# A change to a kernel

A Trainium2 kernel in raw Bass. Each change is traced through the code before it is run; then its result is given, and at the end why.

## The inputs

The reference program's inputs, by name, type and shape:

~~~text
dense_ctx: float32 [1024, 16]
ids: int32 [1024, 32]
tbl_0: float32 [12500, 16]
tbl_1: float32 [1250, 16]
tbl_2: float32 [12500, 16]
tbl_3: float32 [125000, 16]
tbl_4: float32 [12500, 16]
tbl_5: float32 [1250, 16]
tbl_6: float32 [1250, 16]
tbl_7: float32 [1000, 16]
tbl_8: float32 [1000, 16]
tbl_9: float32 [1250, 16]
tbl_10: float32 [12500, 16]
tbl_11: float32 [12500, 16]
tbl_12: float32 [125000, 16]
tbl_13: float32 [125000, 16]
tbl_14: float32 [1250, 16]
tbl_15: float32 [12500, 16]
tbl_16: float32 [12500, 16]
tbl_17: float32 [125000, 16]
tbl_18: float32 [1250, 16]
tbl_19: float32 [1000, 16]
tbl_20: float32 [1000, 16]
tbl_21: float32 [125000, 16]
tbl_22: float32 [125000, 16]
tbl_23: float32 [125000, 16]
tbl_24: float32 [125000, 16]
tbl_25: float32 [1000, 16]
tbl_26: float32 [12500, 16]
tbl_27: float32 [125000, 16]
tbl_28: float32 [12500, 16]
tbl_29: float32 [1250, 16]
tbl_30: float32 [125000, 16]
tbl_31: float32 [1000, 16]
W_top1: float32 [208, 512]
b_top1: float32 [512]
W_top2: float32 [512, 256]
b_top2: float32 [256]
W_top3: float32 [256, 1]
L0_rec_W0: float32 [32, 32, 64]
L0_rec_W1: float32 [32, 64, 64]
L0_rec_W2: float32 [32, 64, 64]
~~~

## The kernel

This version passes the check below.

~~~python
from contextlib import ExitStack
import concourse.bass as bass
from concourse import mybir
F32 = mybir.dt.float32
F32R = mybir.dt.float32r
I32 = mybir.dt.int32
ALU = mybir.AluOpType
ACT = mybir.ActivationFunctionType
AX_X = mybir.AxisListType.X
P = 128
BATCH = 1024
FIELDS = 32
DIM = 16
MAPS = 64
DENSE = 16
HID1, HID2 = 512, 256
ROWS = [12500, 1250, 12500, 125000, 12500, 1250, 1250, 1000, 1000, 1250, 12500, 12500, 125000, 125000, 1250,
        12500, 12500, 125000, 1250, 1000, 1000, 125000, 125000, 125000, 125000, 1000, 12500, 125000, 12500,
        1250, 125000, 1000]
COLS = BATCH * DIM
HALF = 512
PAIR = 2 * HALF
STEPS = COLS // PAIR
STEP_B = BATCH // STEPS
HALF_B = STEP_B // 2
QUART = P // FIELDS
GATHERS = STEP_B // QUART
GROUP = 2
TILES = FIELDS * MAPS // P
POOL_TILES = 3
GROUPS = -(-(TILES - POOL_TILES) // GROUP)
TWICE = 4
TWICE_GROUPS = TWICE // GROUP
GROUP_TILES = [range(GROUP * g, min(GROUP * (g + 1), TILES - POOL_TILES)) for g in range(GROUPS)]
POOL_RANGE = range(TILES - POOL_TILES, TILES)
SHIFT_TILES = 4
SHIFT_GROUPS = SHIFT_TILES // GROUP
SHIFT_RANGES = [range(GROUP * g, GROUP * (g + 1)) for g in range(SHIFT_GROUPS)]
LOW_BEFORE = 3
SHIFT_BEHIND = 5
X0_BEFORE = 2
POOL_BEFORE = 5
EARLY_GATHERS = 11
FIRST_GATHERS = 8
BEFORE_SQUARES = 10
FIRST_BANKS = 4
BANKS = 2 * SHIFT_TILES
RING = 4
PER_STEP = 2 * GROUPS + SHIFT_GROUPS
X0_LOADS = 16 * QUART
def first(s):
    return isinstance(s, int) and s == 0
def cin_tower_kernel(nc, table, ids, id_offset, dense_t, w0_a, w0_b, w0_sq, w1, w2, shifts,
                     wt1_a, wt1_b, bt1, wt2, bt2, wt3, x0_rows, x0_parts, out):
    with ExitStack() as ctx:
        def sb(name, shape, dt=F32):
            return ctx.enter_context(nc.sbuf_tensor(name, shape, dt))
        def bank(name):
            return ctx.enter_context(nc.psum_tensor(name, [P, HALF], F32))
        def sem(name):
            return ctx.enter_context(nc.semaphore(name))
        ids_sb = sb("ids_sb", [P, BATCH // QUART], I32)
        off_sb = sb("off_sb", [P, GATHERS], I32)
        row_first = sb("row_first", [P, 3, GATHERS], I32)
        row_sb = sb("row_sb", [P, 2, GATHERS], I32)
        emb = sb("emb", [P, 2, GATHERS * DIM])
        emb_hi = sb("emb_hi", [P, 2, GATHERS * DIM], F32R)
        emb_lo = sb("emb_lo", [P, 2, GATHERS * DIM], F32R)
        shifts_sb = sb("shifts_sb", [2 * FIELDS, SHIFT_TILES, P], F32R)
        x0hl = sb("x0hl", [2 * FIELDS, PAIR], F32R)
        w0s_sb = sb("w0s_sb", [P, SHIFT_TILES, MAPS])
        wsq_sb = sb("wsq_sb", [P, MAPS])
        w1_sb = sb("w1_sb", [P, TILES, MAPS])
        w2_sb = sb("w2_sb", [P, TILES, MAPS])
        x0x4 = sb("x0x4", [P, PAIR])
        x0sh = sb("x0sh", [P, SHIFT_TILES, PAIR])
        x0bc = sb("x0bc", [P, TILES + TWICE + POOL_TILES, PAIR])
        prod = sb("prod", [P, RING, GROUP, PAIR])
        squares = sb("squares", [P, PAIR])
        pool_prod = sb("pool_prod", [P, POOL_TILES, PAIR])
        shifts_in = pool_prod[0:2 * FIELDS, 0, 0:SHIFT_TILES * P].rearrange("p (t c) -> p t c", c=P)
        w0a_sb = pool_prod[:, 1, 0:SHIFT_TILES * MAPS].rearrange("p (t k) -> p t k", k=MAPS)
        w0b_sb = pool_prod[:, 1, SHIFT_TILES * MAPS:2 * SHIFT_TILES * MAPS].rearrange("p (t k) -> p t k", k=MAPS)
        wsq_in = pool_prod[:, 2, 0:MAPS]
        x1_sb = sb("x1_sb", [P, 2, HALF])
        x2_sb = sb("x2_sb", [P, 2, HALF])
        relu = sb("relu", [P, 3, HALF])
        z = sb("z", [P, 3, STEPS * HALF_B])
        zt_a = x0bc[:, 3, :]
        zt_b = x0bc[0:MAPS + DENSE, 0, :]
        wt1a_sb = x0bc[:, 1, 0:HID1]
        wt1b_sb = x0bc[0:MAPS + DENSE, 1, HID1:2 * HID1]
        wt2_sb = x0bc[:, 2, :].rearrange("p (k n) -> p k n", n=HID2)
        wt3_sb = sb("wt3_sb", [P, HID2 // P])
        bt1_sb = sb("bt1_sb", [P, HID1 // P])
        bt2_sb = sb("bt2_sb", [P, HID2 // P])
        h1 = x0bc[:, 5:7, :].rearrange("p a (b n) -> p (a b) n", b=2)
        h2 = x0bc[:, 7:8, :].rearrange("p a (b n) -> p (a b) n", b=2)
        y_sb = x0bc[0:1, 4, :]
        y0_ps, y1_ps, y2_ps = bank("y0_ps"), bank("y1_ps"), bank("y2_ps")
        shift_ps = bank("shift_ps")
        x1_ps = ctx.enter_context(nc.psum_tensor("x1_ps", [P, 2, HALF], F32))
        x2_ps = ctx.enter_context(nc.psum_tensor("x2_ps", [P, 2, HALF], F32))
        mlp_ps = [x1_ps[:, 0, :], x1_ps[:, 1, :], x2_ps[:, 0, :], x2_ps[:, 1, :]]
        ids_in = sem("ids_in")
        weights_in = sem("weights_in")
        mlp_in = sem("mlp_in")
        gathered = [sem(f"gathered{i}") for i in range(2)]
        scratch_out = [sem(f"scratch_out{i}") for i in range(2)]
        x0_in = sem("x0_in")
        x0hl_in = sem("x0hl_in")
        high_done = sem("high_done")
        low_done = sem("low_done")
        shifted = sem("shifted")
        shift_copied = sem("shift_copied")
        bc_in = [sem(f"bc_in{g}") for g in range(GROUPS)]
        bc_pool_in = sem("bc_pool_in")
        w0_ready = sem("w0_ready")
        products = sem("products")
        products_used = sem("products_used")
        pool_products = sem("pool_products")
        pool_products_used = sem("pool_products_used")
        x0_placed = sem("x0_placed")
        squared = sem("squared")
        squares_used = sem("squares_used")
        relu_done = [sem(f"relu{l}_done") for l in range(3)]
        spread_done = [sem(f"spread{l}_done") for l in range(2)]
        copied = [sem(f"copied{l}") for l in range(2)]
        summed = [sem(f"summed{l}") for l in range(3)]
        zt_ready = sem("zt_ready")
        mlp_mm = sem("mlp_mm")
        mlp_act = sem("mlp_act")
        stored = sem("stored")
        def layer0_end(s):
            return SHIFT_GROUPS if first(s) else s * PER_STEP - (GROUPS - SHIFT_GROUPS)
        def layer1_end(s):
            return PER_STEP * s + SHIFT_GROUPS + GROUPS
        def layer2_end(s, last=False):
            return PER_STEP * s + SHIFT_GROUPS + PER_STEP - (SHIFT_GROUPS if last else 0)
        def place(turn, t):
            if turn == 1 and t < TWICE:
                return TILES + t
            if turn == 1 and t >= POOL_RANGE[0]:
                return TILES + TWICE + t - POOL_RANGE[0]
            return t
        assert PER_STEP % RING == 0
        def slot0(s):
            return 0 if first(s) else (SHIFT_GROUPS + GROUPS) % RING
        SLOT1 = SHIFT_GROUPS % RING
        def slot2(last=False):
            return (SHIFT_GROUPS + GROUPS + (0 if last else SHIFT_GROUPS)) % RING
        def shift_bank(s, k):
            return [shift_ps[:], y1_ps[:], y2_ps[:], x2_ps[:, 0, :]][k % FIRST_BANKS] if first(s) else shift_ps[:]
        block = ctx.enter_context(nc.Block())
        def cols(s):
            return bass.ds(s * PAIR, PAIR)
        @block.sync
        def _(sp):
            sp.dma_start(ids_sb[:], ids).then_inc(ids_in, 16)
            sp.dma_start(off_sb[:], id_offset).then_inc(ids_in, 16)
            for dst, src in ((w0a_sb, w0_a), (w0b_sb, w0_b), (wsq_in, w0_sq), (w1_sb[:], w1), (w2_sb[:], w2),
                             (shifts_in, shifts)):
                sp.dma_start(dst, src).then_inc(weights_in, 16)
            def store_scratch(s, turn):
                sp.wait_ge(low_done, s + 1)
                for rows, part in ((x0_rows[:, cols(s)], emb[:]), (x0_parts[0:FIELDS, cols(s)], emb_hi[:]),
                                   (x0_parts[FIELDS:2 * FIELDS, cols(s)], emb_lo[:])):
                    sp.dma_start(rows.rearrange("f (q c) -> f q c", q=QUART),
                                 part.bitcast(F32)[:, turn, :]).then_inc(scratch_out[turn], 16)
            def load_parts(s, turn, n):
                if not first(s):
                    sp.wait_ge(shifted, s * BANKS)
                sp.wait_ge(scratch_out[turn], n * 48)
                sp.dma_start(x0hl[:].bitcast(F32), x0_parts[:, cols(s)]).then_inc(x0hl_in, 16)
            def load_x0(s):
                for g in range(QUART):
                    sp.dma_start(x0x4[FIELDS * g:FIELDS * (g + 1), :], x0_rows[:, cols(s)]).then_inc(x0_in, 16)
            def load_broadcast(s, turn, tiles, arrived):
                view = x0_rows[:, cols(s)].rearrange("(t h) c -> h t c", h=2)
                a, b = tiles[0], tiles[-1] + 1
                to = place(turn, a)
                for h in range(2):
                    sp.dma_start(x0bc[MAPS * h:MAPS * (h + 1), to:to + b - a, :],
                                 view[h, a:b].unsqueeze(0).to_broadcast([MAPS, b - a, PAIR])).then_inc(arrived, 16)
            def step(s, turn, n=None):
                if not first(s):
                    sp.wait_ge(products, layer2_end(s - 1))
                for g in range(TWICE_GROUPS):
                    load_broadcast(s + 1, 1 - turn, GROUP_TILES[g], bc_in[g])
                if not first(s):
                    sp.wait_ge(pool_products, s * 2)
                load_broadcast(s + 1, 1 - turn, POOL_RANGE, bc_pool_in)
                if n is not None and not first(s):
                    store_scratch(s + 2, turn)
                    load_parts(s + 2, turn, n)
                for g in range(TWICE_GROUPS, GROUPS):
                    if g == X0_BEFORE and n is not None and not first(s):
                        sp.wait_ge(products_used, layer0_end(s + 1))
                        load_x0(s + 2)
                    sp.wait_ge(products, layer2_end(s) - GROUPS + g + 1)
                    load_broadcast(s + 1, 1 - turn, GROUP_TILES[g], bc_in[g])
                if first(s):
                    store_scratch(2, 0)
                    load_parts(2, 0, n)
                    sp.wait_ge(products_used, layer0_end(1))
                    load_x0(2)
            store_scratch(0, 0)
            load_parts(0, 0, 1)
            load_x0(0)
            for g in range(GROUPS):
                if g == 3:
                    sp.wait_ge(gathered[1], 16 * GATHERS)
                load_broadcast(0, 0, GROUP_TILES[g], bc_in[g])
                if g == 0:
                    load_broadcast(0, 0, POOL_RANGE, bc_pool_in)
                if g == 3:
                    store_scratch(1, 1)
                if g == 4:
                    load_parts(1, 1, 1)
            sp.wait_ge(products_used, layer0_end(0))
            load_x0(1)
            step(0, 0, 2)
            with sp.Fori(0, (STEPS - 4) // 2) as i:
                step(i * 2 + 1, 1, i + 2)
                step(i * 2 + 2, 0, i + 3)
            step(STEPS - 3, 1, STEPS // 2)
            step(STEPS - 2, 0)
            sp.wait_ge(products, layer2_end(STEPS - 2))
            for dst, src in ((wt1a_sb, wt1_a), (wt1b_sb, wt1_b), (wt2_sb, wt2), (wt3_sb[:], wt3),
                             (bt1_sb[:], bt1), (bt2_sb[:], bt2), (zt_b[MAPS:, :], dense_t)):
                sp.dma_start(dst, src).then_inc(mlp_in, 16)
            sp.wait_ge(mlp_act, 2 * (HID1 // P + HID2 // P + 1))
            sp.dma_start(out.rearrange("b o -> o b"), y_sb).then_inc(stored, 16)
            sp.wait_ge(stored, 16)
        @block.gpsimd
        def _(pool):
            pool.wait_ge(ids_in, 32)
            def rows(s, turn, n):
                pool.wait_ge(scratch_out[turn], n * 48)
                pool.tensor_tensor(row_sb[:, turn, :], ids_sb[:, bass.ds(s * GATHERS, GATHERS)], off_sb[:], ALU.add)
                pool.drain()
            def gather(turn, row, part):
                for n in range(GATHERS)[part]:
                    pool.indirect_dma_start(emb[:, turn, DIM * n:DIM * (n + 1)], None, table,
                                            bass.IndirectOffsetOnAxis(row[:, n:n + 1], 0)
                                            ).then_inc(gathered[turn], 16)
            def square(s):
                pool.wait_ge(x0_in, X0_LOADS * (s + 1))
                if not first(s):
                    pool.wait_ge(squares_used, s)
                pool.tensor_tensor(squares[:], x0x4[:], x0x4[:], ALU.mult).then_inc(squared, 1)
            def layer(s, turn, l, x):
                pool.wait_ge(copied[l - 1], 4 * (s + 1))
                if l == 1:
                    pool.wait_ge(bc_pool_in, 32 * (s + 1))
                if not (first(s) and l == 1):
                    pool.wait_ge(pool_products_used, s * 2 + l - 1)
                at = place(turn, POOL_RANGE[0])
                pool.tensor_tensor(pool_prod[:], x0bc[:, at:at + POOL_TILES, :],
                                   x[:].rearrange("p h c -> p (h c)").unsqueeze(1).to_broadcast([P, POOL_TILES, PAIR]),
                                   ALU.mult).then_inc(pool_products, 1)
            def step(s, turn, n=None):
                layer(s, turn, 1, x1_sb)
                if first(s):
                    pool.wait_ge(scratch_out[0], 48)
                    gather(0, row_first[:, 2], slice(0, FIRST_GATHERS))
                if not (isinstance(s, int) and s == STEPS - 1):
                    square(s + 1)
                row = row_sb[:, 1 - turn]
                if first(s):
                    gather(0, row_first[:, 2], slice(FIRST_GATHERS, None))
                elif n is not None:
                    rows(s + 3, 1 - turn, n)
                    gather(1 - turn, row, slice(0, EARLY_GATHERS))
                layer(s, turn, 2, x2_sb)
                if first(s):
                    rows(3, 1, n)
                    gather(1, row, slice(None))
                elif n is not None:
                    gather(1 - turn, row, slice(EARLY_GATHERS, None))
            pool.tensor_tensor(row_first[:], ids_sb[:, 0:3 * GATHERS].rearrange("p (s n) -> p s n", s=3),
                               off_sb[:].unsqueeze(1).to_broadcast([P, 3, GATHERS]), ALU.add)
            pool.drain()
            gather(0, row_first[:, 0], slice(None))
            gather(1, row_first[:, 1], slice(0, BEFORE_SQUARES))
            square(0)
            gather(1, row_first[:, 1], slice(BEFORE_SQUARES, None))
            pool.wait_ge(w0_ready, 4)
            step(0, 0, 1)
            with pool.Fori(0, (STEPS - 4) // 2) as i:
                step(i * 2 + 1, 1, i + 2)
                step(i * 2 + 2, 0, i + 2)
            for s in range(STEPS - 3, STEPS):
                step(s, s % 2)
        @block.vector
        def _(dve):
            dve.wait_ge(weights_in, 16 * 6)
            dve.tensor_tensor(w0s_sb[:], w0a_sb, w0b_sb, ALU.add).then_inc(w0_ready, 1)
            dve.tensor_scalar(wsq_sb[:], wsq_in, 1.0 / QUART, None, ALU.mult).then_inc(w0_ready, 1)
            dve.wait_ge(w0_ready, 1)
            own = slice(P - FIELDS, P)
            dve.tensor_copy(w0s_sb[own, SHIFT_TILES - 1, :], w0a_sb[own, SHIFT_TILES - 1, :]).then_inc(w0_ready, 1)
            def product(end, slot, count, left, right, fresh=False):
                if not fresh:
                    dve.wait_ge(products_used, end - RING)
                right = right[:].rearrange("p h c -> p (h c)").unsqueeze(1).to_broadcast([P, count, PAIR])
                dve.tensor_tensor(prod[:, slot, 0:count, :], left, right, ALU.mult).then_inc(products, 1)
            def low(s, turn, n):
                dve.wait_ge(high_done, s + 1)
                if not (isinstance(n, int) and n == 1):
                    dve.wait_ge(scratch_out[turn], (n - 1) * 48)
                dve.tensor_tensor(emb_lo[:, turn, :], emb[:, turn, :], emb_hi[:, turn, :].bitcast(F32),
                                  ALU.subtract).then_inc(low_done, 1)
            def layer0(s):
                dve.wait_ge(x0_placed, s + 1)
                for g in range(SHIFT_GROUPS):
                    dve.wait_ge(shift_copied, BANKS * s + 2 * GROUP * (g + 1))
                    end = layer0_end(s) - SHIFT_GROUPS + g + 1
                    product(end, (slot0(s) + g) % RING, GROUP, x0sh[:, GROUP * g:GROUP * (g + 1), :], x1_ps, first(s))
            def layer(s, turn, l, x, slot, end, low_of=None, low_before=LOW_BEFORE):
                dve.wait_ge(spread_done[l - 1], 4 * (s + 1))
                for g in range(GROUPS):
                    if low_of is not None and g == low_before:
                        low(*low_of)
                    if l == 1:
                        dve.wait_ge(bc_in[g], 32 * (s + 1))
                    at, count = place(turn, GROUP_TILES[g][0]), len(GROUP_TILES[g])
                    product(end - GROUPS + g + 1, (slot + g) % RING, count, x0bc[:, at:at + count, :], x,
                            first(s) and l == 1 and SHIFT_GROUPS + g < RING)
            def sums(s, l):
                dve.wait_ge(relu_done[l], s + 1)
                dve.tensor_reduce(z[:, l, bass.ds(s * HALF_B, HALF_B)],
                                  relu[:, l, :].rearrange("p (b d) -> p b d", d=DIM), AX_X,
                                  ALU.add).then_inc(summed[l], 1)
            def step(s, turn, n=None, last=False):
                low_of = None if n is None else (s + 2, turn, n)
                if first(s):
                    layer(0, 0, 1, x1_ps, SLOT1, layer1_end(0), (1, 1, 1), 1)
                else:
                    layer(s, turn, 1, x1_ps, SLOT1, layer1_end(s), low_of)
                sums(s, 0)
                if not first(s):
                    sums(s - 1, 2)
                if not last:
                    layer0(s + 1)
                layer(s, turn, 2, x2_ps, slot2(last), layer2_end(s, last), low_of if first(s) else None)
                sums(s, 1)
            dve.tensor_copy(shifts_sb[:], shifts_in).then_inc(w0_ready, 1)
            low(0, 0, 1)
            layer0(0)
            step(0, 0, 2)
            with dve.Fori(0, (STEPS - 4) // 2) as i:
                step(i * 2 + 1, 1, i + 2)
                step(i * 2 + 2, 0, i + 3)
            step(STEPS - 3, 1, STEPS // 2)
            step(STEPS - 2, 0)
            step(STEPS - 1, 1, last=True)
            sums(STEPS - 1, 2)
            for l in range(3):
                dve.wait_ge(summed[l], STEPS)
            for l, dst in enumerate((zt_a[0:MAPS, :], zt_a[MAPS:P, :], zt_b[0:MAPS, :])):
                halves = dst.rearrange("p (s h b) -> p s h b", h=2, b=HALF_B)
                for h in range(2):
                    dve.tensor_copy(halves[:, :, h, :],
                                    z[MAPS * h:MAPS * (h + 1), l, :].rearrange("p (s b) -> p s b", b=HALF_B)
                                    ).then_inc(zt_ready, 1)
        @block.scalar
        def _(act):
            def high(s, turn, n):
                act.wait_ge(gathered[turn], n * 16 * GATHERS)
                if not (isinstance(n, int) and n == 1):
                    act.wait_ge(scratch_out[turn], (n - 1) * 48)
                act.activation(emb_hi[:, turn, :], emb[:, turn, :], ACT.Copy).then_inc(high_done, 1)
            def copy_shifts(s, part=slice(None)):
                for k in range(BANKS)[part]:
                    act.wait_ge(shifted, BANKS * s + k + 1)
                    act.activation(x0sh[:, k // 2, HALF * (k % 2):HALF * (k % 2 + 1)], shift_bank(s, k),
                                   ACT.Copy).then_inc(shift_copied, 1)
            def place_x0(s):
                act.wait_ge(x0_in, X0_LOADS * (s + 1))
                if not first(s):
                    act.wait_ge(products, layer1_end(s - 1))
                act.activation(x1_ps[:].rearrange("p h c -> p (h c)"), x0x4[:], ACT.Copy).then_inc(x0_placed, 1)
            def finish(s, l, ps, x=None, x_sb=None):
                if x is not None:
                    for to, done in ((x, spread_done[l]), (x_sb, copied[l])):
                        for h in range(2):
                            for copy in range(2):
                                act.activation(to[MAPS * copy:MAPS * (copy + 1), h, :],
                                               ps[MAPS * h:MAPS * (h + 1), :], ACT.Relu).then_inc(done, 1)
                if not first(s):
                    act.wait_ge(summed[l], s)
                act.activation(relu[:, l, :], ps[:], ACT.Relu).then_inc(relu_done[l], 1)
            def step(s, turn=None, n=None, last=False):
                if turn is not None and not first(s):
                    high(s + 2, turn, n)
                if isinstance(s, int) and s < 2:
                    copy_shifts(s + 1)
                if not last:
                    place_x0(s + 1)
                act.wait_ge(products_used, layer1_end(s))
                finish(s, 1, y1_ps, x2_ps, x2_sb)
                if not last:
                    act.wait_ge(products_used, layer0_end(s + 1))
                    finish(s + 1, 0, y0_ps, x1_ps, x1_sb)
                if first(s):
                    high(2, turn, n)
                elif turn is not None:
                    copy_shifts(s + 2)
                act.wait_ge(products_used, layer2_end(s, last))
                finish(s, 2, y2_ps)
            high(0, 0, 1)
            copy_shifts(0, slice(0, BANKS // 2))
            place_x0(0)
            copy_shifts(0, slice(BANKS // 2, None))
            act.wait_ge(products_used, layer0_end(0))
            finish(0, 0, y0_ps, x1_ps, x1_sb)
            high(1, 1, 1)
            step(0, 0, 2)
            step(1, 1, 2)
            with act.Fori(1, (STEPS - 2) // 2) as i:
                step(i * 2, 0, i + 2)
                step(i * 2 + 1, 1, i + 2)
            step(STEPS - 2)
            step(STEPS - 1, last=True)
            act.wait_ge(mlp_in, 16 * 7)
            n = 0
            for c in range(2):
                for j in range(HID1 // P):
                    n += 1
                    act.wait_ge(mlp_mm, n)
                    act.activation(h1[:, j, :], mlp_ps[(n - 1) % 4], ACT.Relu,
                                   bias=bt1_sb[:, j:j + 1]).then_inc(mlp_act, 1)
                for j in range(HID2 // P):
                    n += 1
                    act.wait_ge(mlp_mm, n)
                    act.activation(h2[:, j, :], mlp_ps[(n - 1) % 4], ACT.Relu,
                                   bias=bt2_sb[:, j:j + 1]).then_inc(mlp_act, 1)
                n += 1
                act.wait_ge(mlp_mm, n)
                act.activation(y_sb[:, HALF * c:HALF * (c + 1)], mlp_ps[(n - 1) % 4][0:1, :],
                               ACT.Copy).then_inc(mlp_act, 1)
        @block.tensor
        def _(pe):
            def contract(ps, w, moving, first, final):
                for h in range(2):
                    last = pe.matmul(ps[MAPS * h:MAPS * (h + 1), :], w, moving[:, HALF * h:HALF * (h + 1)],
                                     start=first, stop=final)
                return last
            def shift(s, k):
                if k == 0:
                    pe.wait_ge(x0hl_in, 16 * (s + 1))
                if not first(s):
                    pe.wait_ge(shift_copied, BANKS * s + k)
                elif k >= FIRST_BANKS:
                    pe.wait_ge(shift_copied, k - FIRST_BANKS + 1)
                pe.matmul(shift_bank(s, k), shifts_sb[:, k // 2, :], x0hl[:, HALF * (k % 2):HALF * (k % 2 + 1)],
                          start=True, stop=True).then_inc(shifted, 1)
            def groups(end, slot, tiles, ps, w, start, pool_number=None, shifts_of=None):
                for g, group in enumerate(tiles):
                    if g == POOL_BEFORE:
                        pe.wait_ge(pool_products, pool_number)
                        for t in POOL_RANGE:
                            last = contract(ps, w[:, t, :], pool_prod[:, t - POOL_RANGE[0], :], False, False)
                        last.then_inc(pool_products_used, 1)
                    pe.wait_ge(products, end - len(tiles) + g + 1)
                    for t in group:
                        if shifts_of is not None and 0 <= t - SHIFT_BEHIND < BANKS:
                            shift(shifts_of, t - SHIFT_BEHIND)
                        last = contract(ps, w[:, t, :], prod[:, (slot + g) % RING, t - group[0], :],
                                        start and t == 0, g == len(tiles) - 1 and t == group[-1])
                    last.then_inc(products_used, 1)
            def layer0(s):
                if not first(s):
                    pe.wait_ge(relu_done[0], s)
                pe.wait_ge(squared, s + 1)
                contract(y0_ps, wsq_sb[:], squares[:], True, False).then_inc(squares_used, 1)
                groups(layer0_end(s), slot0(s), SHIFT_RANGES, y0_ps, w0s_sb, False)
            def layer(s, l, ps, w, slot, end, shifts_of=None):
                if not first(s):
                    pe.wait_ge(relu_done[l], s)
                groups(end, slot, GROUP_TILES, ps, w, True, s * 2 + l, shifts_of)
            def step(s, more=True, last=False):
                layer(s, 1, y1_ps, w1_sb, SLOT1, layer1_end(s), s + 1 if isinstance(s, int) and s < 2 else None)
                if not last:
                    layer0(s + 1)
                layer(s, 2, y2_ps, w2_sb, slot2(last), layer2_end(s, last),
                      s + 2 if more and not first(s) else None)
            pe.wait_ge(w0_ready, 4)
            pe.wait_ge(weights_in, 16 * 6)
            for k in range(BANKS):
                shift(0, k)
            layer0(0)
            step(0)
            step(1)
            with pe.Fori(2, STEPS - 2) as s:
                step(s)
            step(STEPS - 2, more=False)
            step(STEPS - 1, more=False, last=True)
            pe.wait_ge(zt_ready, 6)
            pe.wait_ge(mlp_in, 16 * 7)
            n = 0
            def target():
                if n >= 4:
                    pe.wait_ge(mlp_act, n - 3)
                return mlp_ps[n % 4]
            for c in range(2):
                b = slice(HALF * c, HALF * (c + 1))
                for j in range(HID1 // P):
                    ps = target()
                    out_f = slice(P * j, P * (j + 1))
                    pe.matmul(ps, wt1a_sb[:, out_f], zt_a[:, b], start=True, stop=False)
                    pe.matmul(ps, wt1b_sb[:, out_f], zt_b[:, b], start=False, stop=True).then_inc(mlp_mm, 1)
                    n += 1
                for j in range(HID2 // P):
                    ps = target()
                    pe.wait_ge(mlp_act, n - j)
                    for k in range(HID1 // P):
                        last = pe.matmul(ps, wt2_sb[:, k, P * j:P * (j + 1)], h1[:, k, :], start=k == 0,
                                         stop=k == HID1 // P - 1)
                    last.then_inc(mlp_mm, 1)
                    n += 1
                ps = target()
                pe.wait_ge(mlp_act, n)
                for k in range(HID2 // P):
                    last = pe.matmul(ps[0:1, :], wt3_sb[:, k:k + 1], h2[:, k, :], start=k == 0,
                                     stop=k == HID2 // P - 1)
                last.then_inc(mlp_mm, 1)
                n += 1
def kernel(**inputs):
    import numpy as np
    import concourse.bacc as bacc
    from concourse.bass_utils import run_bass_kernel_spmd
    get = {k: np.asarray(v) for k, v in inputs.items()}
    w0 = get["L0_rec_W0"]
    m = np.arange(FIELDS)
    shift = QUART * np.arange(SHIFT_TILES)[None, None, :] + np.arange(QUART)[:, None, None] + 1
    other = (m[None, :, None] + shift) % FIELDS
    own = np.broadcast_to(m[None, :, None], other.shape)
    pick = other.reshape(P, SHIFT_TILES).T[None] == m[:, None, None]
    offsets = np.concatenate([[0], np.cumsum(ROWS)[:-1]]).astype(np.int32)
    def rows_of(w):
        return w.reshape(TILES, P, MAPS).transpose(1, 0, 2)
    arrays = {
        "table": np.concatenate([get[f"tbl_{f}"] for f in range(FIELDS)], axis=0),
        "ids": get["ids"].T.reshape(FIELDS, STEPS, QUART, GATHERS).transpose(0, 2, 1, 3).reshape(P, -1),
        "id_offset": np.repeat(offsets, QUART)[:, None].repeat(GATHERS, axis=1),
        "dense_t": get["dense_ctx"].T,
        "w0_a": w0[own, other].reshape(P, SHIFT_TILES, MAPS),
        "w0_b": w0[other, own].reshape(P, SHIFT_TILES, MAPS),
        "w0_sq": np.tile(w0[m, m], (QUART, 1)),
        "w1": rows_of(get["L0_rec_W1"]),
        "w2": rows_of(get["L0_rec_W2"]),
        "shifts": np.tile(pick.astype(np.float32), (2, 1, 1)),
        "wt1_a": get["W_top1"][0:P],
        "wt1_b": get["W_top1"][P:],
        "bt1": get["b_top1"].reshape(HID1 // P, P).T,
        "wt2": get["W_top2"].reshape(HID1 // P, P, HID2).transpose(1, 0, 2),
        "bt2": get["b_top2"].reshape(HID2 // P, P).T,
        "wt3": get["W_top3"].reshape(HID2 // P, P).T,
    }
    arrays = {k: np.ascontiguousarray(a) for k, a in arrays.items()}
    nc = bacc.Bacc("TRN2", target_bir_lowering=False, num_devices=1)
    args = [nc.dram_tensor(k, a.shape, mybir.dt.from_np(a.dtype), kind="ExternalInput").ap()
            for k, a in arrays.items()]
    x0_rows = nc.dram_tensor("x0_rows", [FIELDS, COLS], F32, kind="Internal").ap()
    x0_parts = nc.dram_tensor("x0_parts", [2 * FIELDS, COLS], F32, kind="Internal").ap()
    out = nc.dram_tensor("out", [BATCH, 1], F32, kind="ExternalOutput").ap()
    cin_tower_kernel(nc, *args, x0_rows, x0_parts, out)
    r = run_bass_kernel_spmd(nc, [arrays], core_ids=[0])
    return r.results[0]["out"]
~~~

## The check

Each version is built for the chip and then run in the instruction-level simulator with its race detector on. The run must end, and the outputs must be finite and agree with the reference within bounds. A version can fail by a data race, a semaphore race, a deadlock, NaN or inf, wrong values, a read of memory that it has not written, or a refusal by the build. The simulator fills memory that was never written with NaN and refuses most reads of bytes that still belong to an earlier tile.

## Change 1, to the kernel above

~~~diff
--- before.py
+++ after.py
@@ -28,11 +28,13 @@
 GROUP = 2
 TILES = FIELDS * MAPS // P
 POOL_TILES = 3
-GROUPS = -(-(TILES - POOL_TILES) // GROUP)
+POOL_RANGES = {1: range(TILES - POOL_TILES, TILES), 2: range(TILES - POOL_TILES - 1, TILES)}
+GROUP_TILES = {1: [range(0, 2), range(2, 4), range(4, 6), range(6, 8), range(8, 10), range(10, 12), range(12, 13)],
+               2: [range(0, 2), range(2, 4), range(4, 6), range(6, 8), range(8, 10), range(10, 11), range(11, 12)]}
+GROUPS = len(GROUP_TILES[1])
+LOADS = GROUP_TILES[1]
 TWICE = 4
 TWICE_GROUPS = TWICE // GROUP
-GROUP_TILES = [range(GROUP * g, min(GROUP * (g + 1), TILES - POOL_TILES)) for g in range(GROUPS)]
-POOL_RANGE = range(TILES - POOL_TILES, TILES)
 SHIFT_TILES = 4
 SHIFT_GROUPS = SHIFT_TILES // GROUP
 SHIFT_RANGES = [range(GROUP * g, GROUP * (g + 1)) for g in range(SHIFT_GROUPS)]
@@ -41,8 +43,6 @@
 X0_BEFORE = 2
 POOL_BEFORE = 5
 EARLY_GATHERS = 11
-FIRST_GATHERS = 8
-BEFORE_SQUARES = 10
 FIRST_BANKS = 4
 BANKS = 2 * SHIFT_TILES
 RING = 4
@@ -77,7 +77,7 @@
         x0bc = sb("x0bc", [P, TILES + TWICE + POOL_TILES, PAIR])
         prod = sb("prod", [P, RING, GROUP, PAIR])
         squares = sb("squares", [P, PAIR])
-        pool_prod = sb("pool_prod", [P, POOL_TILES, PAIR])
+        pool_prod = sb("pool_prod", [P, len(POOL_RANGES[2]), PAIR])
         shifts_in = pool_prod[0:2 * FIELDS, 0, 0:SHIFT_TILES * P].rearrange("p (t c) -> p t c", c=P)
         w0a_sb = pool_prod[:, 1, 0:SHIFT_TILES * MAPS].rearrange("p (t k) -> p t k", k=MAPS)
         w0b_sb = pool_prod[:, 1, SHIFT_TILES * MAPS:2 * SHIFT_TILES * MAPS].rearrange("p (t k) -> p t k", k=MAPS)
@@ -140,8 +140,8 @@
         def place(turn, t):
             if turn == 1 and t < TWICE:
                 return TILES + t
-            if turn == 1 and t >= POOL_RANGE[0]:
-                return TILES + TWICE + t - POOL_RANGE[0]
+            if turn == 1 and t >= TILES - POOL_TILES:
+                return t + TWICE + POOL_TILES
             return t
         assert PER_STEP % RING == 0
         def slot0(s):
@@ -186,10 +186,10 @@
                 if not first(s):
                     sp.wait_ge(products, layer2_end(s - 1))
                 for g in range(TWICE_GROUPS):
-                    load_broadcast(s + 1, 1 - turn, GROUP_TILES[g], bc_in[g])
+                    load_broadcast(s + 1, 1 - turn, LOADS[g], bc_in[g])
                 if not first(s):
                     sp.wait_ge(pool_products, s * 2)
-                load_broadcast(s + 1, 1 - turn, POOL_RANGE, bc_pool_in)
+                load_broadcast(s + 1, 1 - turn, POOL_RANGES[1], bc_pool_in)
                 if n is not None and not first(s):
                     store_scratch(s + 2, turn)
                     load_parts(s + 2, turn, n)
@@ -197,8 +197,12 @@
                     if g == X0_BEFORE and n is not None and not first(s):
                         sp.wait_ge(products_used, layer0_end(s + 1))
                         load_x0(s + 2)
-                    sp.wait_ge(products, layer2_end(s) - GROUPS + g + 1)
-                    load_broadcast(s + 1, 1 - turn, GROUP_TILES[g], bc_in[g])
+                    if g < GROUPS - 1:
+                        after = max(k for k in range(GROUPS) if set(GROUP_TILES[2][k]) & set(LOADS[g]))
+                        sp.wait_ge(products, layer2_end(s) - GROUPS + after + 1)
+                    else:
+                        sp.wait_ge(pool_products, s * 2 + 2)
+                    load_broadcast(s + 1, 1 - turn, LOADS[g], bc_in[g])
                 if first(s):
                     store_scratch(2, 0)
                     load_parts(2, 0, n)
@@ -210,9 +214,9 @@
             for g in range(GROUPS):
                 if g == 3:
                     sp.wait_ge(gathered[1], 16 * GATHERS)
-                load_broadcast(0, 0, GROUP_TILES[g], bc_in[g])
+                load_broadcast(0, 0, LOADS[g], bc_in[g])
                 if g == 0:
-                    load_broadcast(0, 0, POOL_RANGE, bc_pool_in)
+                    load_broadcast(0, 0, POOL_RANGES[1], bc_pool_in)
                 if g == 3:
                     store_scratch(1, 1)
                 if g == 4:
@@ -244,31 +248,25 @@
                     pool.indirect_dma_start(emb[:, turn, DIM * n:DIM * (n + 1)], None, table,
                                             bass.IndirectOffsetOnAxis(row[:, n:n + 1], 0)
                                             ).then_inc(gathered[turn], 16)
-            def square(s):
-                pool.wait_ge(x0_in, X0_LOADS * (s + 1))
-                if not first(s):
-                    pool.wait_ge(squares_used, s)
-                pool.tensor_tensor(squares[:], x0x4[:], x0x4[:], ALU.mult).then_inc(squared, 1)
             def layer(s, turn, l, x):
                 pool.wait_ge(copied[l - 1], 4 * (s + 1))
                 if l == 1:
                     pool.wait_ge(bc_pool_in, 32 * (s + 1))
                 if not (first(s) and l == 1):
                     pool.wait_ge(pool_products_used, s * 2 + l - 1)
-                at = place(turn, POOL_RANGE[0])
-                pool.tensor_tensor(pool_prod[:], x0bc[:, at:at + POOL_TILES, :],
-                                   x[:].rearrange("p h c -> p (h c)").unsqueeze(1).to_broadcast([P, POOL_TILES, PAIR]),
-                                   ALU.mult).then_inc(pool_products, 1)
+                parts = [POOL_RANGES[1]] if l == 1 else [POOL_RANGES[1], POOL_RANGES[2][0:1]]
+                for tiles in parts:
+                    at, to, count = place(turn, tiles[0]), tiles[0] - POOL_RANGES[2][0], len(tiles)
+                    last = pool.tensor_tensor(
+                        pool_prod[:, to:to + count], x0bc[:, at:at + count, :],
+                        x[:].rearrange("p h c -> p (h c)").unsqueeze(1).to_broadcast([P, count, PAIR]), ALU.mult)
+                last.then_inc(pool_products, 1)
             def step(s, turn, n=None):
                 layer(s, turn, 1, x1_sb)
+                row = row_sb[:, 1 - turn]
                 if first(s):
                     pool.wait_ge(scratch_out[0], 48)
-                    gather(0, row_first[:, 2], slice(0, FIRST_GATHERS))
-                if not (isinstance(s, int) and s == STEPS - 1):
-                    square(s + 1)
-                row = row_sb[:, 1 - turn]
-                if first(s):
-                    gather(0, row_first[:, 2], slice(FIRST_GATHERS, None))
+                    gather(0, row_first[:, 2], slice(None))
                 elif n is not None:
                     rows(s + 3, 1 - turn, n)
                     gather(1 - turn, row, slice(0, EARLY_GATHERS))
@@ -282,9 +280,7 @@
                                off_sb[:].unsqueeze(1).to_broadcast([P, 3, GATHERS]), ALU.add)
             pool.drain()
             gather(0, row_first[:, 0], slice(None))
-            gather(1, row_first[:, 1], slice(0, BEFORE_SQUARES))
-            square(0)
-            gather(1, row_first[:, 1], slice(BEFORE_SQUARES, None))
+            gather(1, row_first[:, 1], slice(None))
             pool.wait_ge(w0_ready, 4)
             step(0, 0, 1)
             with pool.Fori(0, (STEPS - 4) // 2) as i:
@@ -324,7 +320,7 @@
                         low(*low_of)
                     if l == 1:
                         dve.wait_ge(bc_in[g], 32 * (s + 1))
-                    at, count = place(turn, GROUP_TILES[g][0]), len(GROUP_TILES[g])
+                    at, count = place(turn, GROUP_TILES[l][g][0]), len(GROUP_TILES[l][g])
                     product(end - GROUPS + g + 1, (slot + g) % RING, count, x0bc[:, at:at + count, :], x,
                             first(s) and l == 1 and SHIFT_GROUPS + g < RING)
             def sums(s, l):
@@ -376,6 +372,11 @@
                     act.wait_ge(shifted, BANKS * s + k + 1)
                     act.activation(x0sh[:, k // 2, HALF * (k % 2):HALF * (k % 2 + 1)], shift_bank(s, k),
                                    ACT.Copy).then_inc(shift_copied, 1)
+            def square(s):
+                act.wait_ge(x0_in, X0_LOADS * (s + 1))
+                if not first(s):
+                    act.wait_ge(squares_used, s)
+                act.activation(squares[:], x0x4[:], ACT.Square).then_inc(squared, 1)
             def place_x0(s):
                 act.wait_ge(x0_in, X0_LOADS * (s + 1))
                 if not first(s):
@@ -397,6 +398,7 @@
                 if isinstance(s, int) and s < 2:
                     copy_shifts(s + 1)
                 if not last:
+                    square(s + 1)
                     place_x0(s + 1)
                 act.wait_ge(products_used, layer1_end(s))
                 finish(s, 1, y1_ps, x2_ps, x2_sb)
@@ -412,6 +414,7 @@
             high(0, 0, 1)
             copy_shifts(0, slice(0, BANKS // 2))
             place_x0(0)
+            square(0)
             copy_shifts(0, slice(BANKS // 2, None))
             act.wait_ge(products_used, layer0_end(0))
             finish(0, 0, y0_ps, x1_ps, x1_sb)
@@ -456,12 +459,12 @@
                     pe.wait_ge(shift_copied, k - FIRST_BANKS + 1)
                 pe.matmul(shift_bank(s, k), shifts_sb[:, k // 2, :], x0hl[:, HALF * (k % 2):HALF * (k % 2 + 1)],
                           start=True, stop=True).then_inc(shifted, 1)
-            def groups(end, slot, tiles, ps, w, start, pool_number=None, shifts_of=None):
+            def groups(end, slot, tiles, ps, w, start, pool_number=None, pool_tiles=None, shifts_of=None):
                 for g, group in enumerate(tiles):
                     if g == POOL_BEFORE:
                         pe.wait_ge(pool_products, pool_number)
-                        for t in POOL_RANGE:
-                            last = contract(ps, w[:, t, :], pool_prod[:, t - POOL_RANGE[0], :], False, False)
+                        for t in pool_tiles:
+                            last = contract(ps, w[:, t, :], pool_prod[:, t - POOL_RANGES[2][0], :], False, False)
                         last.then_inc(pool_products_used, 1)
                     pe.wait_ge(products, end - len(tiles) + g + 1)
                     for t in group:
@@ -479,7 +482,7 @@
             def layer(s, l, ps, w, slot, end, shifts_of=None):
                 if not first(s):
                     pe.wait_ge(relu_done[l], s)
-                groups(end, slot, GROUP_TILES, ps, w, True, s * 2 + l, shifts_of)
+                groups(end, slot, GROUP_TILES[l], ps, w, True, s * 2 + l, POOL_RANGES[l], shifts_of)
             def step(s, more=True, last=False):
                 layer(s, 1, y1_ps, w1_sb, SLOT1, layer1_end(s), s + 1 if isinstance(s, int) and s < 2 else None)
                 if not last:
~~~

### Trace

1. Hunks in order.
 - Constants: `POOL_RANGES` is {1: 13..15, 2: 12..15}. `GROUP_TILES[1]` covers tiles 0..12 and `GROUP_TILES[2]` covers 0..11, each in seven groups. `LOADS` is the layer 1 list.
 - `FIRST_GATHERS` and `BEFORE_SQUARES` go; `SHIFT_BEHIND = 5` lies between hunks and is unchanged.
 - `pool_prod` grows from 3 to 4 slots. `place` is rewritten for tiles 13 and up.
 - sync: loads go by `LOADS`; their waits on `products` use `after`; the last load waits on `pool_products`.
 - gpsimd: `square` goes; `layer` issues one or two multiplies; gathers are no longer split.
 - vector: group tiles are chosen by `l`.
 - scalar: gains `square` (`squares`, `squared`, `squares_used`).
 - tensor: `groups` takes `pool_tiles`; `layer` passes `GROUP_TILES[l]` and `POOL_RANGES[l]`.

2. Space, bytes per partition.
 - ids, offsets and rows: 1024+64+192+128 = 1408. The three emb buffers: 6144, giving 7552.
 - shifts_sb 2048, x0hl 4096, w0s 1024, wsq 256: 14976.
 - w1 and w2 8192, x0x4 4096, x0sh 16384: 43648.
 - x0bc 23·4096 = 94208: 137856. prod 32768: 170624. squares 4096: 174720. pool_prod 16384: 191104.
 - x1_sb and x2_sb 8192, relu 6144, z 6144, small biases 32: 211616.
 The Trainium skill's SBUF page gives 224 KiB less 16 KiB of scratch, about 208 KiB. The sum leaves about 1,200 bytes, so it fits unless padding is large.

3. Does `place` still give the same slots? `place(1, 13)` = 13+4+3 = 20, formerly 16+4+0 = 20. `place(1, 12)` = 12, single-buffered as before. The values agree.

4. Is x0bc tile 12 read safely by gpsimd in layer 2? Its layer 2 has no wait on `bc_in[6]`. It waits for `copied[1] >= 4(s+1)`, which scalar gives after `products_used >= layer1_end(s)`. That needs the vector's group 6 product, which waited for `bc_in[6] >= 32(s+1)`. The chain is complete.

5. Is tile 12 overwritten too early? At g = 6 sync waits for `pool_products >= 2s+2`, after gpsimd's layer 2 read. The vector's layer 1 read precedes it through the chain of step 4. For g = 5, `LOADS[5]` = {10, 11} meets groups 5 and 6 of layer 2, so `after` = 6 and the wait is `layer2_end(s)`. For g = 2, 3, 4 `after` equals g. These waits cover every reader.

6. pool_prod slots. Layer 1 writes 1:4 and the tensor engine reads t−12 = 1, 2, 3. Layer 2 writes 1:4, then 0:1, and reads 0..3. Only the second multiply increments `pool_products`. Each Q7 core is strict FIFO by the Trainium skill's TensorE page, and the increment needs all eight cores, so the earlier multiply is finished too. Writes follow `pool_products_used >= 2s+l-1`. The staging data in slots 0..2 is released by `pool.wait_ge(w0_ready, 4)`.

7. `square` on scalar. `act.activation(squares[:], x0x4[:], ACT.Square)` is an SBUF to SBUF operation in fp32, a legal form. It waits for `x0_in` and `squares_used >= s`. The next `load_x0` waits for `products_used >= layer0_end(..)`, and the tensor engine waits for `squared` before those groups, so x0x4 is not overwritten under the read. At start, scalar copies shifts 0..3, places, squares, then copies 4..7; tensor `shift(0, 4..7)` needs `shift_copied` 1..4 only. No cycle appears.

8. Gathers. `gather(1, row_first[:, 1])` needs nothing from the removed square, and `gather(0, row_first[:, 2])` keeps `scratch_out[0] >= 48`. `rows(s+3)` waits on the store of s+1, issued in sync's step s−1, before sync's new wait on `pool_products` in step s. That wait adds no cycle by itself.

9. The tensor engine's `groups` also issues the shift matmuls: `if shifts_of is not None and 0 <= t - SHIFT_BEHIND < BANKS: shift(shifts_of, t - SHIFT_BEHIND)`. BANKS is 8, so k = 0..7 needs t = 5..12. This sits inside `for t in group`, not in the pool loop. Does each list reach t = 12?
 - Layer 1: `GROUP_TILES[1]` ends with `range(12, 13)`. Steps 0 and 1 issue shifts of 1 and 2 here, eight each.
 - Layer 2: `GROUP_TILES[2]` ends with `range(11, 12)`. t stops at 11, so k stops at 6. Tile 12 is in `pool_tiles`, whose loop calls only `contract`.

10. Counts of `shifted`. Prologue 8, step 0 layer 1 for s=1: 16, step 1 layer 1 for s=2: 24. Step 1 layer 2 has `shifts_of` = 3 (`more and not first(s)`), giving seven: 31. Scalar's `step(1, 1, 2)` takes `elif turn is not None: copy_shifts(s + 2)`, and for k = 7 waits for `shifted >= 8·3+7+1` = 32.

11. Can the missing increment come later? The tensor engine goes on to step 2. Layer 1 there can run: `finish(2, 0, ...)` was done before `copy_shifts(3)`, and `relu_done[1]` has reached 2. It passes `shifts_of=None`, since the s in the `Fori` is not an int. Then `layer0(3)` waits for `squared >= 4`. That is `square(3)` in scalar's step 2, behind the blocked wait. The tensor engine never reaches layer 2 of step 2, where the next shift would come, and `shift(4, 0)` would itself need `shift_copied >= 32`. Scalar, tensor and then the others stop.

12. Remaining places: the MLP reuse of x0bc 0..7 does not touch tile 12 or 20..22; sync's load for step 15 is ordered as in step 5. Nothing fails there.

13. Weighing: the accesses of steps 4 to 7 are ordered and legal. The missing `shift(3, 7)` is certain on every schedule and leaves `shifted` at 31 against a wait for 32. No wrong value can reach the output before that stop. The forecast is a hang in scalar's step 1, with the tensor engine stuck on `squared >= 4`.

Verdict before the run: it deadlocks (chance of passing: 2 in 100).

### Result

The version deadlocked.

~~~text
DeadlockException: Deadlock detected!
simulate(): machine quiescent with 22 timeline(s) still parked — deadlock:
  Core 0: PE waits for DVE, DVE waits for ACT, ACT waits for PE.
  The program has branches, so an instruction said to be still to come may never run.
  Core 0: PE is stuck at I-2068 (Matmult, kernel.py:450): products (Sem122) is 37 and must be >= 38. DVE I-970 (TensorTensor, kernel.py:303) adds 1 on each pass of its loop, and DVE is stuck in that loop at I-2522; 77 more instructions would add to it.
  Core 0: DVE is stuck at I-2522 (FusedRegOps, just before kernel.py:308): high_done (Sem109) is 4 and must be >= 5. ACT I-1527 (Activation, kernel.py:369) would add 1, but comes 7 instructions after I-1506, where ACT is stuck; 1 more instruction would add to it.
  Core 0: ACT is stuck at I-1506 (Activation, kernel.py:373): shifted (Sem111) is 31 and must be >= 32. PE I-2154 (Matmult, kernel.py:460) would add 1, but comes 53 instructions after I-2068, where PE is stuck; 6 more instruc
~~~

## Trying a fix

Steps 9 and 10 found it: `shifted` 31 against 32, no `shift(3, 7)`. Step 11 misplaces PE: `products` 37 of 38 is layer 1 of step 2, behind `low(4)` awaiting `high_done` 5. `SHIFT_BEHIND` 4 maps eight shifts to tiles 4..11, in both layers' lists.

~~~diff
--- before.py
+++ after.py
@@ -40,5 +40,5 @@
 SHIFT_RANGES = [range(GROUP * g, GROUP * (g + 1)) for g in range(SHIFT_GROUPS)]
 LOW_BEFORE = 3
-SHIFT_BEHIND = 5
+SHIFT_BEHIND = 4
 X0_BEFORE = 2
 POOL_BEFORE = 5
~~~

Both lists reach tile 11, so every call with `shifts_of` issues eight shifts and `shifted` gains 8. `shift(s, 0)` moves from tile 5 to tile 4, still in group 2, whose `products_used` comes only at the group's end, so no new cycle appears. No space or count changes. What remains at risk is what the hang hid: the SBUF total and, in later steps, the gpsimd multiply without its own increment, tile 12's reload and the `Square` activation. Each appears ordered or legal. Chance of passing: 88 in 100.

The patched version passed the check.

The run confirms that `SHIFT_BEHIND = 4` ends the deadlock and shows no hidden fault; the patched version was not run on a chip. The patch cures the fault, adds no wait and keeps the whole change. The forecast's reason names only `shift(s, 0)`, "still in group 2"; in layer 1's list k = 1, 3, 5 and 7 move a group earlier, and in layer 2's list k = 1, 3, 5 and 6 do, while k = 7 is issued there for the first time; no cycle closes. The try also lists the SBUF total among what the hang hid, but the version had been built before it deadlocked, so its buffers fit. Calling `shift` from the pool loop for tile 12, with `SHIFT_BEHIND` left at 5, would not have cured layer 2: that loop runs before tiles 10 and 11, so `shift(s, 7)` would wait for `shift_copied >= 8s+7` before k = 5 and 6 are issued, and the kernel would hang there.

## Why change 1 failed

The rule comes from the code: every count that a wait asks for must be reached by increments that can still run. Before the change both layers used one group list, which ended with tile 12, so the last shift always had a tile to ride on. A chip would hang too, since the wait is unsatisfiable; the Trainium skill's page on debugging hangs lists such waits as a cause.

The trace in hindsight. The forecast of a deadlock was right, and steps 9 and 10 decided it.

Step 11 is false in "Layer 1 there can run": layer 1 of step 2 stops at its fourth group, because `LOW_BEFORE = 3` puts the vector's `low` in front of that group's product. Its "Then `layer0(3)` waits for `squared >= 4`" is therefore never reached, and step 13 repeats the slip in "with the tensor engine stuck on `squared >= 4`".

Step 1's "gathers are no longer split" is too broad, with no effect on the verdict: the gathers from `row_first` are whole now, but those after `rows(s + 3, 1 - turn, n)` are still split at `EARLY_GATHERS`.

The first run settles step 2's doubt about padding: the version was built and simulated before it deadlocked.

To carry over. When tiles move from one loop to another, check every side action keyed to the tile index in the old loop, and recount its increments per layer against the waits that expect a fixed number.
